# Moving the last group's routing, ranking and tile tables to earlier trips of the expert tile loop, with a second base buffer and a later pad wait

A Trainium2 kernel in raw Bass, reviewed for correctness before it was run.

## The reference

~~~python
import numpy as np
import jax
import jax.numpy as jnp
def _softmax(x, axis=-1):
    return jax.nn.softmax(x, axis=axis)
def _gelu(x):
    return jax.nn.gelu(x, approximate=True)
def _silu(x):
    return jax.nn.silu(x)
def _sigmoid(x):
    return jax.nn.sigmoid(x)
def _layernorm(x, axis=-1, eps=1e-05):
    m = jnp.mean(x, axis=axis, keepdims=True)
    v = jnp.var(x, axis=axis, keepdims=True)
    return (x - m) / jnp.sqrt(v + eps)
def _scatter_add(tgt, idx, src, axis=0):
    return tgt.at[idx].add(src)
def _segment_sum(src, seg, n):
    return jax.ops.segment_sum(src, seg, n)
kernel_name = 'mk_seq_postln_d1_jaxref_r8_343fdb'
def setup_inputs(seed: int=0):
    np.random.seed(seed)
    _w = jnp.asarray
    def _L0_attn_setup():
        import jax, jax.numpy as jnp
        import numpy as np
        NUM_HEADS = 16
        HIDDEN = 128
        HEAD_DIM = HIDDEN // NUM_HEADS
        B, L = (2, 256)
        key = jax.random.key(seed)
        ks = jax.random.split(key, 5)
        scale = 1.0 / np.sqrt(HIDDEN)
        return {'x': jax.random.normal(ks[0], (B, L, HIDDEN), dtype=jnp.float32), 'Wq': jax.random.normal(ks[1], (HIDDEN, HIDDEN), dtype=jnp.float32) * scale, 'Wk': jax.random.normal(ks[2], (HIDDEN, HIDDEN), dtype=jnp.float32) * scale, 'Wv': jax.random.normal(ks[3], (HIDDEN, HIDDEN), dtype=jnp.float32) * scale, 'Wo': jax.random.normal(ks[4], (HIDDEN, HIDDEN), dtype=jnp.float32) * scale}
    _L0_attn_in = _L0_attn_setup()
    def _L0_ffn_setup():
        import jax, jax.numpy as jnp
        import numpy as np
        B, L, D = (2, 128, 128)
        HID, E, K = (256, 8, 2)
        key = jax.random.key(seed)
        ks = jax.random.split(key, 4)
        std = 0.02
        return {'x': jax.random.normal(ks[0], (B, L, D), dtype=jnp.float32), 'router_scale': jnp.ones((D,), dtype=jnp.float32), 'router_w': jax.random.normal(ks[1], (D, E), dtype=jnp.float32) * std, 'gating_w': jax.random.normal(ks[2], (E, 2, HID, D), dtype=jnp.float32) * std, 'linear_w': jax.random.normal(ks[3], (E, HID, D), dtype=jnp.float32) * std, 'per_expert_scale': jnp.ones((E,), dtype=jnp.float32)}
    _L0_ffn_in = _L0_ffn_setup()
    _d = {'L0_attn_x': _L0_attn_in['x'], 'L0_attn_Wq': _L0_attn_in['Wq'], 'L0_attn_Wk': _L0_attn_in['Wk'], 'L0_attn_Wv': _L0_attn_in['Wv'], 'L0_attn_Wo': _L0_attn_in['Wo'], 'L0_ffn_router_scale': _L0_ffn_in['router_scale'], 'L0_ffn_router_w': _L0_ffn_in['router_w'], 'L0_ffn_gating_w': _L0_ffn_in['gating_w'], 'L0_ffn_linear_w': _L0_ffn_in['linear_w'], 'L0_ffn_per_expert_scale': _L0_ffn_in['per_expert_scale']}
    _x0 = _d['L0_attn_x']
    _d['L0_attn_x'] = jax.random.normal(jax.random.fold_in(jax.random.key(seed), 1), (1, 2048, 128), dtype=_x0.dtype)
    del _x0
    return _d
def reference(L0_attn_x, L0_attn_Wq, L0_attn_Wk, L0_attn_Wv, L0_attn_Wo, L0_ffn_router_scale, L0_ffn_router_w, L0_ffn_gating_w, L0_ffn_linear_w, L0_ffn_per_expert_scale):
    def _L0_attn_ref(x, Wq, Wk, Wv, Wo):
        import jax, jax.numpy as jnp
        import numpy as np
        NUM_HEADS = 16
        HIDDEN = 128
        HEAD_DIM = HIDDEN // NUM_HEADS
        B, L = (2, 256)
        b, l, _ = x.shape
        q = (x @ Wq.T).reshape(b, l, NUM_HEADS, HEAD_DIM)
        k = (x @ Wk.T).reshape(b, l, NUM_HEADS, HEAD_DIM)
        v = (x @ Wv.T).reshape(b, l, NUM_HEADS, HEAD_DIM)
        q = jax.nn.elu(q) + 1.0
        k = jax.nn.elu(k) + 1.0
        kv = jnp.einsum('blhd,blhe->blhde', k, v)
        kv_cumsum = jnp.cumsum(kv, axis=1)
        k_cumsum = jnp.cumsum(k, axis=1)
        out = jnp.einsum('blhd,blhde->blhe', q, kv_cumsum)
        normalizer = jnp.clip(jnp.einsum('blhd,blhd->blh', q, k_cumsum), 1e-06, None)
        out = out / normalizer[..., None]
        out = out.reshape(b, l, HIDDEN)
        return out @ Wo.T
    def _L0_ffn_ref(x, router_scale, router_w, gating_w, linear_w, per_expert_scale):
        import jax, jax.numpy as jnp
        import numpy as np
        B, L, D = (2, 128, 128)
        HID, E, K = (256, 8, 2)
        d = x.shape[-1]
        var = jnp.mean(jnp.square(x), axis=-1, keepdims=True)
        r_in = x * jax.lax.rsqrt(var + 1e-06)
        r_in = r_in * jax.lax.rsqrt(jnp.array(d, dtype=r_in.dtype)) * router_scale
        logits = jnp.dot(r_in, router_w).astype(jnp.float32)
        probs = jax.nn.softmax(logits, axis=-1)
        _, top_k_idx = jax.lax.top_k(logits, K)
        indicator = jax.nn.one_hot(top_k_idx, probs.shape[-1], dtype=probs.dtype)
        gate_weights = indicator.sum(axis=-2) * probs
        renorm = jnp.sum(gate_weights, axis=-1, keepdims=True)
        renorm = jnp.where(renorm > 0.0, renorm, 1.0)
        weights = probs / renorm
        top_k_w = jnp.take_along_axis(weights, top_k_idx, axis=-1)
        combine = jnp.einsum('blke,blk->ble', indicator, top_k_w)
        combine = combine * per_expert_scale
        gate0 = jnp.einsum('bld,ehd->bleh', x, gating_w[:, 0])
        gate1 = jnp.einsum('bld,ehd->bleh', x, gating_w[:, 1])
        act = jax.nn.gelu(gate0) * gate1
        out = jnp.einsum('bleh,ehd,ble->bld', act, linear_w, combine)
        return out.astype(x.dtype)
    x = L0_attn_x
    x = _layernorm(x + _L0_attn_ref(x, L0_attn_Wq, L0_attn_Wk, L0_attn_Wv, L0_attn_Wo), axis=-1)
    x = _layernorm(x + _L0_ffn_ref(x, L0_ffn_router_scale, L0_ffn_router_w, L0_ffn_gating_w, L0_ffn_linear_w, L0_ffn_per_expert_scale), axis=-1)
    return x
_drawn_inputs = setup_inputs
def setup_inputs(seed=0):
    import zlib
    import numpy as np
    out = dict(_drawn_inputs(seed))
    spreads = {'L0_ffn_router_scale': (1.0, 0.6), 'L0_ffn_per_expert_scale': (1.0, 0.6)}
    factors = {'L0_attn_Wq': 3.459,
     'L0_ffn_router_w': 8.0,
     'L0_ffn_gating_w': 8.0,
     'L0_ffn_linear_w': 8.0}
    for name, (base, spread) in spreads.items():
        noise = np.random.default_rng([zlib.crc32(name.encode()), seed]).standard_normal(out[name].shape)
        drawn = base * np.exp(spread * noise) if base else spread * noise
        out[name] = jnp.asarray(drawn.astype(out[name].dtype))
    for name, factor in factors.items():
        out[name] = (out[name] * factor).astype(out[name].dtype)
    return out
~~~

## The kernel before

This version passed the check below.

Parts that the change does not touch are left out, as marked.

~~~python
from contextlib import ExitStack
import concourse.bass as bass
from concourse import mybir
from concourse.alu_op_type import AluOpType as ALU
F32 = mybir.dt.float32
F32R = mybir.dt.float32r
BF16 = mybir.dt.bfloat16
I32 = mybir.dt.int32
U32 = mybir.dt.uint32
ACT = mybir.ActivationFunctionType
AX = mybir.AxisListType
P = 128
D = 128
T = 2048
CHUNKS = T // P
GROUP = 4
GROUPS = CHUNKS // GROUP
PAIR = 2
PAIRS = CHUNKS // PAIR
PE_PAIRS = (3, 5, 6, 7)
POOL_PAIRS = (1, 2, 4)
V_PAIR = PAIRS - 1
H, HD = 16, 8
HE = HD + 1
KV = H * HE * HD
HEADS = [(0, 6), (6, 12), (12, 16)]
E, K, HID = 8, 2, 256
HB = HID // P
REGION = T + P
SPARE = E * REGION
BUFS = 16
FULL = T * K // P
TILES = FULL + E - 1
QUOTA = [0]
for _chunks in (8, 12):
    QUOTA.append((_chunks * P * K - E * (P - 1) + P - 1) // P)
QUOTA.append(TILES)
PHASES = len(QUOTA) - 1
MOST = max(b - a for a, b in zip(QUOTA, QUOTA[1:]))
CUM0 = 4
POW_AT, ROWS_AT = 5, 7
NSPARE = TILES - FULL
PADS = E + NSPARE
ROW = D + 2
LN_EPS, RMS_EPS, DEN_MIN = 1e-5, 1e-6, 1e-6
BELOW = -3.0e38
CONST = {}
_at = 0
for _name, _n in (("tri", P), ("stri", P), ("ident", P), ("ones", P), ("block", H * HE), ("desc", GROUP * E),
                  ("tok", CHUNKS * K), ("ebase", E), ("tile", MOST), ("row", MOST), ("euler", GROUP), ("half", 2 * GROUP), ("pad", PADS)):
    CONST[_name] = (_at, _at + _n)
    _at += _n
NCONST = _at
class Steps:
    def __init__(self, eng, sem):
        self.eng, self.sem, self.base, self.n = eng, sem, 0, 0
    def start(self, base):
        self.base, self.n = base, 0
    def ready(self, last=0):
        self.eng.wait_ge(self.sem, self.base + self.n - last)
    def did(self, ins):
        ins.then_inc(self.sem, 1)
        self.n += 1
    def chain(self, ins):
        self.did(ins)
        self.ready()
def build(nc, xT, x, wqkv, wo, rw, rscale, pes, gate_w, lin_w, consts, out):
    zbuf = nc.dram_tensor("zbuf", (SPARE + NSPARE * P, ROW), F32, kind="Internal").ap()
    both = nc.dram_tensor("both", (K * T + PADS * P, D), F32, kind="Internal").ap()
    with ExitStack() as ctx:
        def sb(name, shape, dt=F32):
            return ctx.enter_context(nc.sbuf_tensor(name, shape, dt))
        def bank(name, shape):
            return ctx.enter_context(nc.psum_tensor(name, shape, F32))
        def sem(name):
            return ctx.enter_context(nc.semaphore(name))
        C = sb("C", [P, NCONST])
# ... lines 78 to 111 left out
        lgs = sb("lgs", [P, GROUP, E])
        ysum = sb("ysum", [P, CHUNKS])
        negm = sb("negm", [P, CHUNKS])
        ssq = sb("ssq", [P, CHUNKS])
        vare = sb("vare", [P, GROUPS, 2, GROUP])
        vrec = sb("vrec", [P, GROUP])
        vrel = sb("vrel", [P, GROUP])
        root = sb("root", [P, GROUPS, 2, GROUP])
        shift = sb("shift", [P, CHUNKS])
        R = {n: sb("r_" + n, [P, GROUP, E]) for n in ("eq1", "key1", "rest", "eq2", "key2")}
        R1 = {n: sb("r_" + n, [P, GROUP]) for n in ("m1", "k1", "m2", "k2", "gap", "dlog", "elog", "esum")}
        ind = sb("ind", [P, GROUP * E], BF16)
        stri_b = sb("stri_b", [P, P], BF16)
        ones_b = sb("ones_b", [P, P], BF16)
        ind12 = sb("ind12", [P, K, GROUP, E])
        R["ind1"], R["ind2"] = ind12[:, 0], ind12[:, 1]
        pe12 = sb("pe12", [P, K, GROUP, E])
        pe_of = sb("pe_of", [P, K, GROUP])
        w12 = sb("w12", [P, K, GROUP])
        base = sb("base", [P, E])
        pos12 = sb("pos12", [P, K, GROUP, E])
        slot = sb("slot", [P, GROUPS, K, GROUP], I32)
        cnt_i = sb("cnt_i", [P, E], I32)
        nt_i = sb("nt_i", [P, E], I32)
        nt_s = sb("nt_s", [P, E], I32)
        cum = [sb(f"cum{i}", [P, CUM0 + E]) for i in range(4)]
        mcum = sb("mcum", [P, E + 1])
        taken = sb("taken", [P, E])
        done_rows = sb("done_rows", [P, PHASES + 1, E + 1])
        moved = sb("moved", [P, E])
        skip0 = sb("skip0", [P, E])
        skip = sb("skip", [P, E])
        past = sb("past", [1, MOST, E])
        pskip = sb("pskip", [1, MOST, E])
        te_f = sb("te_f", [1, MOST])
        tr_f = sb("tr_f", [1, MOST])
        tile_e = sb("tile_e", [1, TILES], I32)
        tile_r = sb("tile_r", [1, TILES], I32)
        zin = sb("zin", [P, BUFS, ROW])
        zin_hi = sb("zin_hi", [P, 2, P], F32R)
        zin_lo = sb("zin_lo", [P, 2, P], F32R)
# ... lines 153 to 163 left out
        B = [bank(f"bank{i}", [P, 512]) for i in range(8)]
# ... lines 165 to 219 left out
        rank_done = sem("rank_done")
        rank_used = sem("rank_used")
        route_done = sem("route_done")
        wr0_loaded = sem("wr0_loaded")
        scattered = [sem(f"scattered{g}") for g in range(GROUPS)]
        rs_loaded = sem("rs_loaded")
        cnt_done = sem("cnt_done")
        table_done = sem("table_done")
        padded = sem("padded")
        zin_loaded = [sem(f"zin_loaded{j}") for j in range(BUFS)]
        zinTp_done = sem("zinTp_done")
# ... lines 231 to 257 left out
        dve_steps = sem("dve_steps")
        def is_last(g):
            return isinstance(g, int) and g == GROUPS - 1
        def z_of(c):
            return rows[:, c, 0, 0:D]
        def total_of(g):
            c = slice(PAIR * g, PAIR * g + PAIR)
            return sum_ps[g].rearrange("p (c d) -> p c d", d=D) if g in PE_PAIRS else s2[:, c, :]
        def exists(g, m):
            return not isinstance(g, int) or 0 <= GROUP * g + m < CHUNKS
# ... lines 268 to 277 left out
        def at(k):
            return slice(k, k + 1) if isinstance(k, int) else bass.ds(k, 1)
        def after(eng, signal, count):
            if not (isinstance(count, int) and count <= 0):
                eng.wait_ge(signal, count)
        def yout_ps(k):
            return B[6 + (k % 2 if k >= QUOTA[-2] else 0)][:, 0:D]
        def rank_of(g):
            return last_rank_ps if g == GROUPS - 1 else rank_ps
        def tiles(eng, *stages, beside=lambda k: None):
            for k in range(TILES + max(lag for lag, _ in stages)):
# ... lines 289 to 294 left out
        def _(sp):
# ... lines 296 to 311 left out
                e = slice(i * E // GROUP, (i + 1) * E // GROUP)
                sp.dma_start(w_g[:, e, :], gate_w.rearrange("p (e h) -> p e h", e=E)[:, e, :])\
                  .then_inc(wg_loaded[i], 16)
            sp.dma_start(w_l[:, :], lin_w).then_inc(wl_loaded, 16)
            for g in range(2, GROUPS):
                load(g)
            rows_at = [sp.alloc_register(f"tile_row{b}") for b in range(8)]
            def look_up(k):
                sp.reg_load(rows_at[k % 8], tile_r[0:1, k:k + 1])
            def fetch(k):
                b = k % BUFS
                at = sp.snap(rows_at[k % 8], min_val=0, max_val=SPARE + (NSPARE - 1) * P)
                if k >= BUFS:
                    sp.wait_ge(placed[b], 16 * (k // BUFS))
                sp.dma_start(zin[:, b, :], zbuf[bass.ds(at, P), :]).then_inc(zin_loaded[b], 16)
            def fetch_phase(p):
                ahead = range(QUOTA[p], min(QUOTA[p] + 8, QUOTA[p + 1]))
                sp.wait_ge(table_done, p + 1)
                for k in ahead:
                    look_up(k)
                for g in (range(0, 2), range(2, 3), range(3, 4))[p]:
                    sp.wait_ge(scattered[g], 16 * K * GROUP)
                for k in ahead:
                    fetch(k)
                for k in range(ahead.stop, QUOTA[p + 1]):
                    look_up(k)
                    fetch(k)
            fetch_phase(0)
            fetch_phase(1)
            sp.wait_ge(cnt_done, 1)
            sp.wait_ge(pads_done, 1)
            end = sp.alloc_register("rows_end")
            for e in range(E):
                sp.reg_load(end, cnt_i[0:1, e:e + 1])
                at = sp.snap(end, min_val=0, max_val=SPARE - P)
                sp.dma_start(zbuf[bass.ds(at, P), :], pads[:, e, :]).then_inc(padded, 16)
            sp.dma_start(zbuf[SPARE:, :].rearrange("(b p) r -> p b r", p=P), pads[:, E:, :]).then_inc(padded, 16)
            sp.wait_ge(padded, 16 * (E + 1))
            fetch_phase(2)
            for b in range(BUFS):
                sp.wait_ge(placed[b], 16 * ((TILES - b + BUFS - 1) // BUFS))
            for g in range(PAIRS):
                a = K * g * PAIR * P
                sp.dma_start(pl[:, g * PAIR:(g + 1) * PAIR, :, :].rearrange("p c k d -> p c (k d)"),
                             both[a:a + K * PAIR * P, :].rearrange("(c p k) d -> p c (k d)", p=P, k=K))\
                  .then_inc(pl_loaded[g], 16)
            for g in range(PAIRS):
                if g == V_PAIR:
                    sp.wait_ge(res_v_done, PAIR)
                else:
                    sp.wait_ge(res_done, PAIR * (g + 1))
                sp.dma_start(out[g * PAIR * P:(g + 1) * PAIR * P, :].rearrange("(c p) d -> p c d", p=P),
                             res[:, g * PAIR:(g + 1) * PAIR, :]).then_inc(stored, 16)
            sp.wait_ge(stored, 16 * PAIRS)
        @block.gpsimd
        def _(pool):
            pool.dma_start(w_r0[:, :], rw).then_inc(wr0_loaded, 16)
            pool.memset(v1[:, :, :], 1.0).then_inc(pool_set_up, 1)
# ... lines 370 to 393 left out
            def split_low(parts):
                for e in parts:
                    pool.wait_ge(w_hi_done, e + 1)
                    pool.tensor_tensor(w_lo[:, e, :], w_g[:, e, :], w_hi[:, e, :].bitcast(F32),
                                       ALU.subtract).then_inc(w_lo_done, 1)
            def step(g, m, route):
                low = GROUP * g + m - 4
                w_parts = range(2 * low, 2 * low + 2) if 0 <= low < E // 2 else ()
                if route == 0:
                    if g >= 2:
                        scatter(g - 2, (0,))
# ... lines 405 to 407 left out
                if w_parts:
                    split_low(w_parts)
                if route == 0 and g >= 2:
                    scatter(g - 2, (1,))
                if route == 2 and g >= 2:
                    scatter(g - 2, (2, 3))
            for m in range(-2, 2):
                step(0, m, None)
            for g in range(GROUPS):
                for m in range(2, 6):
                    step(g, m, m - 2 if g else None)
            last = GROUPS - 1
            scatter(last - 1, (0,))
            roots(last)
            scatter(last - 1, (1, 2, 3))
            def place(k):
                b = k % BUFS
                pool.wait_ge(yout_done, k + 1)
                pool.indirect_dma_start(
                    both, bass.IndirectOffsetOnAxis(ap=zin[:, b, D + 1:D + 2].bitcast(U32), axis=0),
                    yout[:, b, :], None).then_inc(placed[b], 16)
            for k in range(0, POW_AT):
                place(k)
            pool.wait_ge(dlog_done, GROUPS)
            pool.tensor_tensor(R1["elog"][:, :], const("euler"), R1["dlog"][:, :], ALU.pow).then_inc(elog_done, 1)
            for k in range(POW_AT, ROWS_AT):
                place(k)
            scatter(last)
            for k in range(ROWS_AT, TILES):
                place(k)
            def power(g):
# ... lines 439 to 451 left out
        def _(pe):
# ... lines 453 to 458 left out
            def prefix(g, m):
# ... lines 460 to 464 left out
                for b, (h0, h1) in enumerate(HEADS):
                    after(pe, pre_used, 3 * (n - 1) + b + 1 if not isinstance(g, int) or n else 0)
                    c0, c1 = h0 * HE * HD, h1 * HE * HD
                    pe.matmul(pre_ps[b][:, 0:c1 - c0], const("tri"), kv[:, s, c0:c1], start=True, stop=True)\
# ... lines 469 to 501 left out
            def turn_last_z():
# ... lines 503 to 506 left out
                t.then_inc(zTp_done, 1)
            def last_logits():
                pe.wait_ge(zT_done, GROUPS)
                for i in range(GROUP):
                    t = pe.matmul(last_lg_ps[:, E * i:E * i + E], zT[:, i, :], w_r[:, :], start=True, stop=True)
                t.then_inc(lg_done, 1)
            def ranks(g):
                pe.wait_ge(ind_done, g + 1)
                if g:
                    pe.wait_ge(rank_used, g)
                to = rank_of(g)
                pe.matmul(to, const("ones")[0:1, :],
                          base[0:1, :].unsqueeze(1).to_broadcast([1, GROUP + 1, E]), start=True, stop=False)
                n = GROUP * E
                pe.matmul(to[:, 0:n], stri_b[:, :], ind[:, :], start=False, stop=False)
# ... lines 522 to 530 left out
            pe.wait_ge(w_loaded, 16)
            def step(g, m, route):
                if route == 2:
                    if exists(g, m - 1):
                        prefix(g, m - 1)
                    if exists(g, m + 3):
                        project(g, m + 3)
                    pe.wait_ge(qT_done, GROUP * g + m if exists(g, m - 1) else CHUNKS)
                    turn_z(g - 1)
                    state(g, m - 1)
# ... lines 541 to 546 left out
                    return
                first = isinstance(g, int) and g == 0 and m == 1
                if exists(g, m + 3) and not first:
                    project(g, m + 3)
                if isinstance(g, int) and g == 0 and m == -1:
                    clear_state()
                if exists(g, m - 1):
# ... lines 554 to 558 left out
                if exists(g, m - 1):
                    state(g, m - 1)
                if route == 3:
                    ranks(g - 1)
                elif exists(g, m - 1):
                    inter(g, m - 1)
                if exists(g, m - 2):
                    if isinstance(g, int) and g == 0 and m == 2:
                        pe.wait_ge(set_up, 5)
                        pe.wait_ge(wr_loaded, 32)
                        pe.wait_ge(x_loaded, 16)
                    put_out(g, m - 2)
                if route == 3 and exists(g, m - 1):
                    pe.wait_ge(rank_used, g)
                    inter(g, m - 1)
            groups(pe, step)
# ... lines 575 to 593 left out
                pe.matmul(g, zin_lo[:, b % 2, :], hi, start=False, stop=True).then_inc(gate_done, 1)
                if k + 1 < TILES:
                    look_up(k + 1)
            def output(k, b):
                e = expert_of(k)
                pe.wait_ge(actT_done, k + 1)
                if k == QUOTA[-2]:
                    pe.wait_ge(rank_used, GROUPS)
                after(pe, yout_done, k if k <= QUOTA[-2] else k - 1)
                for h in range(HB):
                    mm = pe.matmul(yout_ps(k), actT[:, b % 2, h, :],
                                   w_l[:, bass.ds(e * (HB * D) + h * D, D)], start=(h == 0), stop=(h == HB - 1))
                mm.then_inc(yp_done, 1)
            def turn_act(k, b):
                pe.wait_ge(act_done, k + 1)
                for h in range(HB):
                    mm = pe.transpose(actT_ps[b % 2][:, h * P:(h + 1) * P], act[:, b % 2, h * P:(h + 1) * P],
                                      const("ident"))
                mm.then_inc(actTp_done, 1)
            def beside(k):
                if k == 3:
                    turn_last_z()
                if k == 5:
                    last_logits()
                if k == 8:
                    ranks(last)
            pe.wait_ge(w_lo_done, E)
            pe.wait_ge(wl_loaded, 16)
            pe.wait_ge(act_in, 3 * CHUNKS)
            pe.wait_ge(rank_used, last)
            look_up(0)
            tiles(pe, (0, turn_in), (1, gates), (3, output), (2, turn_act), beside=beside)
            pe.wait_ge(yout_done, TILES)
            for g in PE_PAIRS:
                c = slice(PAIR * g, PAIR * g + PAIR)
                pe.matmul(sum_ps[g], const("ident"), z_of(c),
                          start=True, stop=False)
            for g in PE_PAIRS:
                c = slice(PAIR * g, PAIR * g + PAIR)
                pe.wait_ge(pl_loaded[g], 16)
                pe.matmul(sum_ps[g], const("ident"), pl[:, c, 0, :], start=False, stop=False)
                pe.matmul(sum_ps[g], const("ident"), pl[:, c, 1, :], start=False, stop=True).then_inc(sum_done, 1)
        @block.scalar
        def _(ac):
            def inputs(g, m):
# ... lines 639 to 664 left out
            def spread(g, chunks=range(GROUP)):
                ac.wait_ge(negm_done, g + 2 if is_last(g) and GROUP - 1 in chunks else g + 1)
                for c in range(GROUP * g + chunks[0], GROUP * g + chunks[-1] + 1):
                    after(ac, ssq_done, c)
                    ac.activation(junk[:, :], y[:, c % (2 * GROUP), :], ACT.Square, bias=negm[:, c:c + 1],
                                  accum_out=ssq[:, c:c + 1]).then_inc(ssq_done, 1)
            def normalise(g, chunks=range(GROUP)):
                ac.wait_ge(shift_done, g + 1)
                ac.wait_ge(root_done, g + 1)
# ... lines 674 to 684 left out
            def copy_logits(g):
                ac.wait_ge(lg_done, g + 1)
                ac.copy(lgs[:, :, :].rearrange("p c e -> p (c e)"), last_lg_ps if is_last(g) else lg_ps)\
                  .then_inc(lgs_done, 1)
            def exp_logits(g):
# ... lines 690 to 696 left out
            ac.wait_ge(pool_set_up, 1)
            def step(g, m, route):
                if route == 1:
                    if exists(g, m - 1):
                        copy_qT(g, m - 1)
                    if exists(g, m - 2):
                        copy_oT(g, m - 2)
                    if exists(g, m + 3):
                        inputs(g, m + 3)
                    normalise(g - 1)
                elif route == 2:
                    if exists(g, m - 1):
                        copy_qT(g, m - 1)
# ... lines 710 to 713 left out
                    if exists(g, m - 2):
                        copy_oT(g, m - 2)
                else:
                    if exists(g, m + 3):
                        inputs(g, m + 3)
                    if exists(g, m - 1):
                        copy_qT(g, m - 1)
                    if exists(g, m - 2):
                        copy_oT(g, m - 2)
                if route == 0:
                    spread(g - 1)
                if route == 3 and is_last(g):
                    spread(g, (2,))
                if exists(g, m - 2):
                    copy_y(g, m - 2)
                if route == 2:
                    exp_logits(g - 1)
                    if is_last(g):
                        spread(g, (0, 1))
                if route == 3:
                    if is_last(g):
                        spread(g, (3,))
                if isinstance(g, int) and g == 0 and m >= 2:
                    split_weights(m - 2)
            groups(ac, step)
            last = GROUPS - 1
            ahead = range(GROUP // 2)
            ac.preload_act_table_set("gelu_apprx_tanh_and_others")
            def split_zin(k, b):
                ac.wait_ge(zinTp_done, k + 1)
                ac.copy(zin_hi[:, b % 2, :], zinT_ps[b % 2][:, 0:P]).then_inc(zin_hi_done, 1)
            def gelu_gate(k, b):
                ac.wait_ge(gate_done, k + 1)
                ac.activation(gelu[:, b % 2, :], gate_ps[b % 2][:, 0:HID], ACT.Gelu_apprx_tanh).then_inc(gelu_done, 1)
            def copy_actT(k, b):
                ac.wait_ge(actTp_done, k + 1)
                ac.copy(actT[:, b % 2, :, :].rearrange("p h t -> p (h t)"), actT_ps[b % 2][:, 0:HID])\
                  .then_inc(actT_done, 1)
            def beside(k):
                if k == 1:
                    normalise(last, ahead)
                if k == 4:
                    copy_last_zT()
                if k == 5:
                    copy_logits(last)
            tiles(ac, (0, split_zin), (1, gelu_gate), (2, copy_actT), beside=beside)
            for g in range(V_PAIR):
                ac.wait_ge(fshift_done, g + 1)
                ac.wait_ge(frs_done, g + 1)
                for j in range(PAIR):
                    i = PAIR * g + j
                    ac.activation(res[:, i, :], total_of(g)[:, j, :], ACT.Identity, bias=fshift[:, i:i + 1],
                                  scale=frs[:, i:i + 1]).then_inc(res_done, 1)
        @block.vector
        def _(ve):
            st = Steps(ve, dve_steps)
            for c in cum:
                st.did(ve.memset(c[:, :], 0.0))
            st.did(ve.memset(done_rows[:, :, :], 0.0))
            ve.memset(zero[:, :], 0.0).then_inc(set_up, 1)
            ve.wait_ge(c_loaded, 16)
            ve.tensor_copy(stri_b[:, :], const("stri")).then_inc(set_up, 1)
            ve.tensor_copy(ones_b[:, :], const("ones")).then_inc(set_up, 1)
            ve.tensor_copy(rows[:, :, :, D + 1].bitcast(I32),
# ... lines 778 to 781 left out
            ve.tensor_scalar(w_r[:, :], w_r0[:, :], w_rs[:, 0:1], None, ALU.mult).then_inc(set_up, 1)
            st.chain(ve.tensor_copy(base[:, :], const("ebase")))
            def heads(t, n=H):
                return t.rearrange("p (h e) -> p h e", e=HE)
# ... lines 786 to 792 left out
            def mask_state(g, m):
                n = GROUP * g + m
                if isinstance(g, int) and n < 1:
                    ve.wait_ge(state_zero, 1)
                else:
                    ve.wait_ge(state_done, n)
                after(ve, inter_done, n - 1)
# ... lines 800 to 844 left out
            def tt(out, a, b, op, last=0):
                st.ready(last)
                st.did(ve.tensor_tensor(out, a, b, op))
            def ts(out, a, s1, s2, op0, op1=None, last=0):
                st.ready(last)
                st.did(ve.tensor_scalar(out, a, s1, s2, op0) if op1 is None else
                       ve.tensor_scalar(out, a, s1, s2, op0, op1))
            def reduce(out, a, op, last=0):
                st.ready(last)
                st.did(ve.tensor_reduce(out, a, AX.X, op))
            def inverse(out, a, last=0):
                st.ready(last)
                st.did(ve.reciprocal(out, a))
            def copy(out, a, last=0):
                st.ready(last)
                st.did(ve.tensor_copy(out, a))
            desc = const("desc").rearrange("p (c e) -> p c e", e=E)
            A = {n: t[:, :, :] for n, t in R.items()} | {n: t[:, :] for n, t in R1.items()}
            def cols(g):
                return slice(GROUP * g, GROUP * g + GROUP)
            def mean(g, a, b):
                ve.wait_ge(y_used, GROUP * g + b)
                c = slice(GROUP * g + a, GROUP * g + b)
                ve.tensor_scalar(negm[:, c], ysum[:, c], -1.0 / D, None, ALU.mult).then_inc(negm_done, 1)
            def mean_and_variance(g, i):
                if i == 1:
                    mean(g, 0, GROUP)
                if i == 4:
                    ve.wait_ge(ssq_done, GROUP * g + GROUP)
# ... lines 874 to 878 left out
                if i == 7:
                    st.ready()
                    ve.tensor_scalar(vare[:, g, 1], vrel[:, :], D * RMS_EPS, None, ALU.add)\
                      .then_inc(vare_done, 1)
            def shifts_of(g):
                ve.wait_ge(root_done, g + 1)
                ve.wait_ge(negm_done, g + 2 if is_last(g) else g + 1)
                ve.tensor_tensor(shift[:, cols(g)], negm[:, cols(g)], root[:, g, 0], ALU.mult)\
                  .then_inc(shift_done, 1)
            def choose(g, i):
                logit = lgs[:, :, :]
                if i == 3:
# ... lines 891 to 898 left out
                if i == 6:
                    st.ready()
                    st.did(ve.scalar_tensor_tensor(out=A["rest"], in0=A["ind1"], scalar=BELOW, in1=logit,
                                                   op0=ALU.mult, op1=ALU.add))
                    reduce(A["m2"], A["rest"], ALU.max)
                if i == 7:
                    tt(A["eq2"], A["rest"], by_token(A["m2"]), ALU.is_equal)
                    tt(A["key2"], A["eq2"], desc, ALU.mult)
                if i == 8:
                    reduce(A["k2"], A["key2"], ALU.max)
                    tt(A["ind2"], desc, by_token(A["k2"]), ALU.is_equal)
                    tt(A["gap"], A["m2"], A["m1"], ALU.subtract, last=1)
                    st.ready(1)
                    ve.tensor_tensor(ind[:, :].rearrange("p (c e) -> p c e", e=E), A["ind1"], A["ind2"],
                                     ALU.add).then_inc(ind_done, 1)
                    st.ready()
                    ve.tensor_tensor(A["dlog"], A["gap"], root[:, g, 1], ALU.mult).then_inc(dlog_done, 1)
            def weigh_and_place(g, i):
                if i == 2:
                    ve.wait_ge(rank_done, g + 1)
                    ve.wait_ge(ind_done, g + 1)
                    tt(pos12[:, :, :, :],
                       by_rank(rank_of(g)[:, 0:GROUP * E].rearrange("p (c e) -> p c e", e=E)), ind12[:, :, :, :],
                       ALU.mult, last=1)
                    st.ready()
                    ve.tensor_copy(base[:, :], rank_of(g)[:, GROUP * E:]).then_inc(rank_used, 1)
                if i == 3:
                    ve.wait_ge(elog_done, g + 1)
                    ts(A["esum"], A["elog"], 1.0, None, ALU.add)
                    tt(pe12[:, :, :, :], pes_b[:, :].unsqueeze(1).unsqueeze(1).to_broadcast([P, K, GROUP, E]),
                       ind12[:, :, :, :], ALU.mult, last=1)
                if i == 4:
                    inverse(w12[:, 0], A["esum"], last=1)
                    reduce(pe_of[:, :, :], pe12[:, :, :, :], ALU.add, last=1)
                if i == 5:
                    tt(w12[:, 1], w12[:, 0], A["elog"], ALU.mult, last=1)
                if i == 6:
                    tt(rows[:, cols(g), :, D].rearrange("p c r -> p r c"), w12[:, :, :], pe_of[:, :, :], ALU.mult)
                if i == 7:
                    st.ready()
                    ve.tensor_reduce(slot[:, g], pos12[:, :, :, :], AX.X, ALU.max).then_inc(route_done, 1)
            behind = range(GROUP // 2, GROUP)
            def normalise_behind():
                g = GROUPS - 1
                ve.wait_ge(shift_done, GROUPS)
                for i in behind:
                    c = GROUP * g + i
                    ve.tensor_scalar(rows[:, c, :, 0:D],
                                     y[:, c % (2 * GROUP), :].unsqueeze(1).to_broadcast([P, K, D]),
                                     root[:, g, 0, i:i + 1], shift[:, c:c + 1], ALU.mult, ALU.add)\
                      .then_inc(v_z_done, 1)
            def centre(g, i):
                if i == 3:
                    shifts_of(g)
            def table(p, i):
                n = QUOTA[p + 1] - QUOTA[p]
                a, b = CONST["tile"]
                num_t = C[0:1, a:a + n]
                a, b = CONST["row"]
                num_r = C[0:1, a:a + n]
                mine = slice(QUOTA[p], QUOTA[p + 1])
                top = cum[3][:, CUM0:]
                if i == 0:
                    st.ready()
                    st.did(ve.scalar_tensor_tensor(out=nt_i[:, :], in0=base[:, :],
                                                   scalar=float(P - 1 if p == PHASES - 1 else 0), in1=const("ebase"),
                                                   op0=ALU.add, op1=ALU.subtract))
                    tt(moved[:, :], done_rows[:, p, 1:], done_rows[:, p, 0:E], ALU.subtract, last=1)
                    ts(nt_s[:, :], nt_i[:, :], P.bit_length() - 1, None, ALU.arith_shift_right, last=1)
                if i == 1:
                    st.ready()
                    st.did(ve.scalar_tensor_tensor(out=cum[0][:, CUM0:], in0=done_rows[:, p, 0:E], scalar=-1.0 / P,
                                                   in1=nt_s[:, :], op0=ALU.mult, op1=ALU.add))
                    ts(skip0[:, :], cum[0][:, CUM0:], float(-P), float(REGION), ALU.mult, ALU.add)
                    tt(cum[1][:, CUM0:], cum[0][:, CUM0:], cum[0][:, CUM0 - 1:-1], ALU.add, last=1)
                if i == 2:
                    tt(skip[:, :], skip0[:, :], moved[:, :], ALU.add, last=1)
                    tt(cum[2][:, CUM0:], cum[1][:, CUM0:], cum[1][:, CUM0 - 2:-2], ALU.add, last=1)
                    tt(cum[3][:, CUM0:], cum[2][:, CUM0:], cum[2][:, CUM0 - 4:-4], ALU.add)
                if i == 3:
                    tt(past[:, 0:n, :], top[0:1, :].unsqueeze(1).to_broadcast([1, n, E]),
                       num_t.unsqueeze(2).to_broadcast([1, n, E]), ALU.is_le)
                    ts(mcum[:, :], cum[3][:, CUM0 - 1:], float(n), None, ALU.min, last=1)
                if i == 4:
                    tt(pskip[:, 0:n, :], past[:, 0:n, :], skip[0:1, :].unsqueeze(1).to_broadcast([1, n, E]),
# ... lines 984 to 986 left out
                if i == 5:
                    reduce(tr_f[:, 0:n], pskip[:, 0:n, :], ALU.add, last=2)
                    ts(tile_e[:, mine], te_f[:, 0:n], float(E - 1), None, ALU.min, last=1)
                    st.ready(2)
                    st.did(ve.scalar_tensor_tensor(out=done_rows[:, p + 1, 0:E], in0=taken[:, :], scalar=float(P),
                                                   in1=done_rows[:, p, 0:E], op0=ALU.mult, op1=ALU.add))
                    st.ready(1)
                    ve.scalar_tensor_tensor(out=tile_r[:, mine], in0=num_r, scalar=done_rows[0:1, p, 0:1],
                                            in1=tr_f[:, 0:n], op0=ALU.add, op1=ALU.add).then_inc(table_done, 1)
            parts = (mean_and_variance, centre, choose, weigh_and_place)
            def step(g, m, route):
                def between(i):
                    if route == 2 and i == 5 and is_last(g):
                        mean(g, 0, GROUP - 1)
                    if route is not None:
                        parts[route](g - 1, i)
                    if route == 1 and is_last(g) and i >= 3:
                        table(0, i - 3)
                if exists(g, m - 1):
                    attend(g, m - 1, between)
                else:
                    if exists(g, m + 2):
                        features(g, m + 2)
                    if isinstance(g, int) and g == 0 and m == 0:
                        mask_state(0, 0)
                    for i in range(9):
                        if route == 3 and i == 2:
                            mean(g, GROUP - 1, GROUP)
                        if route == 3 and i == 5:
                            mean_and_variance(g, 4)
                        if route == 3 and i == 6:
                            mean_and_variance(g, 5)
                            mean_and_variance(g, 6)
                            mean_and_variance(g, 7)
                        between(i)
            groups(ve, step)
            last = GROUPS - 1
            def beside(k):
                if k == 0:
                    shifts_of(last)
                    normalise_behind()
                if k in (1, 2, 3):
                    table(1, 2 * k - 2)
                    table(1, 2 * k - 1)
                if k in (5, 6, 7):
                    choose(last, 2 * k - 7)
                    choose(last, 2 * k - 6)
                if k in (9, 10, 11):
                    weigh_and_place(last, 2 * k - 16)
                    weigh_and_place(last, 2 * k - 15)
                if k == 11:
                    ve.wait_ge(rank_used, GROUPS)
                    ve.tensor_copy(cnt_i[:, :], base[:, :]).then_inc(cnt_done, 1)
                if 11 <= k < 17:
                    table(2, k - 11)
            def rest_zin(k, b):
                ve.wait_ge(zin_hi_done, k + 1)
                ve.tensor_tensor(zin_lo[:, b % 2, :], zinT_ps[b % 2][:, 0:P], zin_hi[:, b % 2, :].bitcast(F32),
                                 ALU.subtract).then_inc(zin_lo_done, 1)
            def activate(k, b):
                ve.wait_ge(gelu_done, k + 1)
                ve.scalar_tensor_tensor(out=act[:, b % 2, :], in0=gelu[:, b % 2, :], scalar=zin[:, b, D:D + 1],
                                        in1=gate_ps[b % 2][:, HID:2 * HID], op0=ALU.mult, op1=ALU.mult)\
                  .then_inc(act_done, 1)
            def take(k, b):
                ve.wait_ge(yp_done, k + 1)
                ve.tensor_copy(yout[:, b, :], yout_ps(k)).then_inc(yout_done, 1)
            tiles(ve, (0, rest_zin), (3, take), (1, activate), beside=beside)
            ve.wait_ge(v_z_done, GROUP // 2)
            ve.wait_ge(z_done, CHUNKS - GROUP // 2)
            def total(g):
                c = slice(PAIR * g, PAIR * g + PAIR)
                if g in POOL_PAIRS:
                    ve.wait_ge(s1_done, POOL_PAIRS.index(g) + 1)
                else:
                    ve.wait_ge(pl_loaded[g], 16)
                    ve.tensor_tensor(s1[:, c, :], pl[:, c, 0, :], pl[:, c, 1, :], ALU.add).then_inc(s1v_done, 1)
                    ve.wait_ge(s1v_done, sum(h not in PE_PAIRS + POOL_PAIRS for h in range(g + 1)))
                ve.tensor_tensor(s2[:, c, :], s1[:, c, :], z_of(c), ALU.add).then_inc(s2_done, 1)
            def statistics(g):
                if g in PE_PAIRS:
                    ve.wait_ge(sum_done, PE_PAIRS.index(g) + 1)
                else:
                    ve.wait_ge(s2_done, sum(h not in PE_PAIRS for h in range(g + 1)))
                for j in range(PAIR):
# ... lines 1072 to 1085 left out
            for g in range(PAIRS + 2):
                if g < PAIRS and g not in PE_PAIRS:
                    total(g)
                if 1 <= g <= PAIRS:
# ... lines 1090 to 1101 left out
def constants():
# ... lines 1103 to 1113 left out
    put("desc", np.tile(E - np.arange(E), GROUP)[None, :])
# ... lines 1115 to 1122 left out
def kernel(**inputs):
# ... lines 1124 to 1143 left out
    args = [nc.dram_tensor("in_" + k, v.shape, F32, kind="ExternalInput").ap() for k, v in arrays.items()]
    out = nc.dram_tensor("out_0", (T, D), F32, kind="ExternalOutput").ap()
# ... lines 1146 to 1149 left out
~~~

## The change

The last token group is routed beside the expert tile loop, and its rows gate the fetch of the third phase of tiles. The change pulls that chain forward: normalising, logits, choice, ranks and weights are done by trip 7 instead of trip 11, and the third table is finished by trip 14. `POW_AT` and `ROWS_AT` drop to 1 and 3, so the Pool engine computes the power and scatters the last rows earlier. `base2` takes the last ranks, the second table is spread between the routing steps, and SP's wait on the pad stores moves behind the table look-ups.

~~~diff
--- before.py
+++ after.py
@@ -37,9 +37,9 @@
 QUOTA.append(TILES)
 PHASES = len(QUOTA) - 1
 MOST = max(b - a for a, b in zip(QUOTA, QUOTA[1:]))
 CUM0 = 4
-POW_AT, ROWS_AT = 5, 7
+POW_AT, ROWS_AT = 1, 3
 NSPARE = TILES - FULL
 PADS = E + NSPARE
 ROW = D + 2
 LN_EPS, RMS_EPS, DEN_MIN = 1e-5, 1e-6, 1e-6
@@ -128,8 +128,9 @@
         pe12 = sb("pe12", [P, K, GROUP, E])
         pe_of = sb("pe_of", [P, K, GROUP])
         w12 = sb("w12", [P, K, GROUP])
         base = sb("base", [P, E])
+        base2 = sb("base2", [P, E])
         pos12 = sb("pos12", [P, K, GROUP, E])
         slot = sb("slot", [P, GROUPS, K, GROUP], I32)
         cnt_i = sb("cnt_i", [P, E], I32)
         nt_i = sb("nt_i", [P, E], I32)
@@ -328,8 +329,10 @@
                 ahead = range(QUOTA[p], min(QUOTA[p] + 8, QUOTA[p + 1]))
                 sp.wait_ge(table_done, p + 1)
                 for k in ahead:
                     look_up(k)
+                if p == PHASES - 1:
+                    sp.wait_ge(padded, 16 * (E + 1))
                 for g in (range(0, 2), range(2, 3), range(3, 4))[p]:
                     sp.wait_ge(scattered[g], 16 * K * GROUP)
                 for k in ahead:
                     fetch(k)
@@ -345,9 +348,8 @@
                 sp.reg_load(end, cnt_i[0:1, e:e + 1])
                 at = sp.snap(end, min_val=0, max_val=SPARE - P)
                 sp.dma_start(zbuf[bass.ds(at, P), :], pads[:, e, :]).then_inc(padded, 16)
             sp.dma_start(zbuf[SPARE:, :].rearrange("(b p) r -> p b r", p=P), pads[:, E:, :]).then_inc(padded, 16)
-            sp.wait_ge(padded, 16 * (E + 1))
             fetch_phase(2)
             for b in range(BUFS):
                 sp.wait_ge(placed[b], 16 * ((TILES - b + BUFS - 1) // BUFS))
             for g in range(PAIRS):
@@ -610,13 +612,13 @@
                     mm = pe.transpose(actT_ps[b % 2][:, h * P:(h + 1) * P], act[:, b % 2, h * P:(h + 1) * P],
                                       const("ident"))
                 mm.then_inc(actTp_done, 1)
             def beside(k):
-                if k == 3:
+                if k == 1:
                     turn_last_z()
+                if k == 2:
+                    last_logits()
                 if k == 5:
-                    last_logits()
-                if k == 8:
                     ranks(last)
             pe.wait_ge(w_lo_done, E)
             pe.wait_ge(wl_loaded, 16)
             pe.wait_ge(act_in, 3 * CHUNKS)
@@ -749,13 +751,13 @@
                 ac.wait_ge(actTp_done, k + 1)
                 ac.copy(actT[:, b % 2, :, :].rearrange("p h t -> p (h t)"), actT_ps[b % 2][:, 0:HID])\
                   .then_inc(actT_done, 1)
             def beside(k):
+                if k == 0:
+                    normalise(last, ahead)
                 if k == 1:
-                    normalise(last, ahead)
-                if k == 4:
                     copy_last_zT()
-                if k == 5:
+                if k == 2:
                     copy_logits(last)
             tiles(ac, (0, split_zin), (1, gelu_gate), (2, copy_actT), beside=beside)
             for g in range(V_PAIR):
                 ac.wait_ge(fshift_done, g + 1)
@@ -920,9 +922,9 @@
                     tt(pos12[:, :, :, :],
                        by_rank(rank_of(g)[:, 0:GROUP * E].rearrange("p (c e) -> p c e", e=E)), ind12[:, :, :, :],
                        ALU.mult, last=1)
                     st.ready()
-                    ve.tensor_copy(base[:, :], rank_of(g)[:, GROUP * E:]).then_inc(rank_used, 1)
+                    ve.tensor_copy((base2 if is_last(g) else base)[:, :], rank_of(g)[:, GROUP * E:]).then_inc(rank_used, 1)
                 if i == 3:
                     ve.wait_ge(elog_done, g + 1)
                     ts(A["esum"], A["elog"], 1.0, None, ALU.add)
                     tt(pe12[:, :, :, :], pes_b[:, :].unsqueeze(1).unsqueeze(1).to_broadcast([P, K, GROUP, E]),
@@ -959,9 +961,9 @@
                 mine = slice(QUOTA[p], QUOTA[p + 1])
                 top = cum[3][:, CUM0:]
                 if i == 0:
                     st.ready()
-                    st.did(ve.scalar_tensor_tensor(out=nt_i[:, :], in0=base[:, :],
+                    st.did(ve.scalar_tensor_tensor(out=nt_i[:, :], in0=(base2 if p == PHASES - 1 else base)[:, :],
                                                    scalar=float(P - 1 if p == PHASES - 1 else 0), in1=const("ebase"),
                                                    op0=ALU.add, op1=ALU.subtract))
                     tt(moved[:, :], done_rows[:, p, 1:], done_rows[:, p, 0:E], ALU.subtract, last=1)
                     ts(nt_s[:, :], nt_i[:, :], P.bit_length() - 1, None, ALU.arith_shift_right, last=1)
@@ -1009,37 +1011,35 @@
                         features(g, m + 2)
                     if isinstance(g, int) and g == 0 and m == 0:
                         mask_state(0, 0)
                     for i in range(9):
-                        if route == 3 and i == 2:
-                            mean(g, GROUP - 1, GROUP)
-                        if route == 3 and i == 5:
-                            mean_and_variance(g, 4)
-                        if route == 3 and i == 6:
-                            mean_and_variance(g, 5)
-                            mean_and_variance(g, 6)
-                            mean_and_variance(g, 7)
                         between(i)
+                    if route == 3:
+                        mean(g, GROUP - 1, GROUP)
+                        for i in (4, 5, 6, 7):
+                            mean_and_variance(g, i)
             groups(ve, step)
             last = GROUPS - 1
             def beside(k):
-                if k == 0:
+                if k == 1:
                     shifts_of(last)
                     normalise_behind()
-                if k in (1, 2, 3):
-                    table(1, 2 * k - 2)
-                    table(1, 2 * k - 1)
-                if k in (5, 6, 7):
-                    choose(last, 2 * k - 7)
-                    choose(last, 2 * k - 6)
-                if k in (9, 10, 11):
-                    weigh_and_place(last, 2 * k - 16)
-                    weigh_and_place(last, 2 * k - 15)
-                if k == 11:
+                if k in (3, 4):
+                    choose(last, 3 * k - 6)
+                    choose(last, 3 * k - 5)
+                    choose(last, 3 * k - 4)
+                if k in (6, 7):
+                    weigh_and_place(last, 3 * k - 16)
+                    weigh_and_place(last, 3 * k - 15)
+                    weigh_and_place(last, 3 * k - 14)
+                if k == 7:
                     ve.wait_ge(rank_used, GROUPS)
-                    ve.tensor_copy(cnt_i[:, :], base[:, :]).then_inc(cnt_done, 1)
-                if 11 <= k < 17:
-                    table(2, k - 11)
+                    ve.tensor_copy(cnt_i[:, :], base2[:, :]).then_inc(cnt_done, 1)
+                if k in (2, 5, 8):
+                    table(1, 2 * (k // 3))
+                    table(1, 2 * (k // 3) + 1)
+                if 9 <= k < 15:
+                    table(2, k - 9)
             def rest_zin(k, b):
                 ve.wait_ge(zin_hi_done, k + 1)
                 ve.tensor_tensor(zin_lo[:, b % 2, :], zinT_ps[b % 2][:, 0:P], zin_hi[:, b % 2, :].bitcast(F32),
                                  ALU.subtract).then_inc(zin_lo_done, 1)
~~~

## The check

The check is the build for the chip, then a run in the instruction-level simulator with its race detector on. The run must end, and the outputs must be finite and agree with the reference within bounds. The ways it can end:

A. it passes
B. a data race: two accesses to the same memory (SBUF, PSUM or DRAM) that nothing orders, a PSUM bank conflict among them
C. a semaphore race: a wait that different increments can meet, or an increment or clear that is not ordered with a wait and can change what the wait sees
D. deadlock or hang: instructions wait on each other for ever, whether the build finds the cycle, the simulator stops, or the run times out
E. NaN or inf turns up in an output or on the way
F. wrong values: finite, but they differ from the reference by more than the check allows
G. a read of memory that was never written or still holds another tile's data, or an access out of bounds
H. the build refuses the kernel: no space, an operand or instruction that the hardware rules do not allow, or a check of the builder such as low-precision accumulation
I. the chip stops the program with an error

## The review, before the run

**Trip numbers.** `QUOTA` is [0, 9, 17, 39]. Tiles 0–8 need table 0, tiles 9–16 need table 1, and tiles 17–38 need table 2 plus the last scatter. The body of `tiles` is not shown, so each result below is taken with `beside(k)` both after and before the stages of trip k.

**Last group's shifts (least trust).** ACT now runs `normalise(last, ahead)` in `beside(0)`. It opens with `ac.wait_ge(shift_done, g + 1)`, which is 4. During the groups, `centre` runs `shifts_of(g)` for groups 0, 1 and 2 only, so `shift_done` stands at 3. The fourth increment comes from `shifts_of(last)`, which the change moved on DVE from `k == 0` to `k == 1`.

- With `beside` after the stages, ACT issues `split_zin(0)` and then waits for `shift_done` 4.
- DVE issues `rest_zin(0)` and has nothing in `beside(0)`. It then enters trip 1 with `rest_zin(1)`, which waits for `zin_hi_done` 2.
- Only `split_zin(1)` supplies that increment, and it stands behind ACT's blocked `normalise`. DVE never reaches `shifts_of(last)`.
- With `beside` first, ACT blocks before `split_zin(0)`. DVE blocks in `rest_zin(0)`, again ahead of its `beside(1)`.

Both placements close the cycle. The old order was sound: DVE made the shifts at 0 and ACT used them at 1. No other code increments `shift_done` or `zin_hi_done`. The Trainium skill, "Trainium Architecture — The Big Picture", says that each engine follows its own instruction stream and that they synchronise only through semaphores. Nothing can therefore step over the blocked wait.

The other engines then stop too. PE waits for the last z in `turn_last_z`. Pool waits for `yout_done` 1 in `place(0)`. SP waits for `table_done` 2.

**Rest of the new schedule, ignoring that cycle.**
- The index arithmetic covers every part once and in order. `choose` runs 3–5 and 6–8 at trips 3 and 4. `weigh_and_place` runs 2–4 and 5–7 at trips 6 and 7. `table(1)` runs 0–5 over trips 2, 5 and 8. `table(2)` runs 0–5 at trips 9–14.
- `table_done` reaches 2 at trip 8, before `rest_zin(9)`. It reaches 3 at trip 14, before tile 17.
- `ranks(last)` at PE trip 5 needs `ind_done` 4 from DVE trip 4, and DVE needs `rank_done` at trip 6. That order holds.
- Pool's `pow` needs `place(0)` (take at trip 3) and `dlog_done` 4 (trip 4). DVE needs `elog_done` at trip 6.
- `scatter(last)` needs `place(2)` (take at trip 5) and the routes of trip 7. Of the `place` calls, `fetch(16)` needs only `place(0)`.

**Buffers.** `base2` is written by the last `weigh_and_place`, with `rank_used` incremented. It is read after `ve.wait_ge(rank_used, GROUPS)` by `cnt_i` and later by `table(2, 0)`. `table(1, 0)` reads the old `base` at trip 2. PE's read of `base` in `ranks(last)` no longer meets a later write. No unwritten read was found.

**`Steps` waits across interleaved blocks.** `last=1` excuses only the newest counted step. With choose steps in between, `table(1, 2)` waits for more of its own inputs, not fewer. `weigh_and_place(last, 2)` likewise covers `ind2`.

**Pads.** The wait for 16 × 9 = 144 on `padded` now follows the look-ups but still precedes every phase-2 fetch. The look-ups read only `tile_r`.

**Variance of the last group.** Moving `mean` and `mean_and_variance` after the loop delays `negm_done` and `vare_done`. The route-3 parts concern group 2 and wait for neither. Pool's `roots(last)` already stood behind a scatter of group 2.

**Numerics, shapes, space.** The arithmetic is unchanged. `base2` adds 32 bytes per partition.

Chances: A 4%, B 3%, C 1%, D 89%, E 0.5%, F 1%, G 0.5%, H 0.5%, I 0.5%.

Forecast: D

## The result

The version deadlocked.

~~~text
DeadlockException: Deadlock detected!
simulate(): machine quiescent with 7 timeline(s) still parked — deadlock:
  core 0 I-1379: parked on SemWait { wait: SyncWait { sync_type: semaphore, id: 141, ant_name: Some("z_done"), wait_mode: sem_ge_imm, wait_value: Some(14), wait_reg: None }, receive_overhead_ns: 12 }
  core 0 I-167: parked on SemWait { wait: SyncWait { sync_type: semaphore, id: 160, ant_name: Some("table_done"), wait_mode: sem_ge_imm, wait_value: Some(2), wait_reg: None }, receive_overhead_ns: 0 }
  core 0 I-3197: parked on SemWait { wait: SyncWait { sync_type: semaphore, id: 140, ant_name: Some("shift_done"), wait_mode: sem_ge_imm, wait_value: Some(4), wait_reg: None }, receive_overhead_ns: 4 }
  core 0 I-4159: parked on SemWait { wait: SyncWait { sync_type: semaphore, id: 181, ant_name: Some("zin_hi_done"), wait_mode: sem_ge_imm, wait_value: Some(2), wait_reg: None }, receive_overhead_ns: 7 }
  core 0 I-4161: parked on DeviceAcquire { device: Engine { engine: DVE, component: WAIT_STAGE }, role: OTHER, parts: DeviceParts { mask: 65535, mode: 0 } }
  core 0 I-4163: parked on DeviceAcquire { device: Engine { engine: DVE, component: WAIT_STAGE }, role: OTHER, parts: DeviceParts { mask: 65535, mode: 0 } }
  core 0 I-700: parked on SemWait { wait: SyncWait { sync_type: semaphore, id: 189, ant_name: Some("yout_done"), wait_mode: sem_ge_imm, wait_value: Some(1), wait_reg: None }, receive_overhead_ns: 8 }
  Core 0: DVE waits for ACT, ACT waits for DVE.
  Core 0: DVE is stuck at I-4159 (TensorTensor, kernel.py:1044): zin_hi_done (Sem181) is 1 and must be >= 2. ACT I-3201 (TensorCopy, kernel.py:746) would add 1, but comes 3 instructions after I-3197, where ACT is stuck; 37 more instructions would add to it.
  Core 0: ACT is stuck at I-3197 (EventSemaphore, just before kernel.py:678): shift_done (Sem140) is 3 and must be >= 4. DVE I-4164 (TensorTensor, kernel.py:888) would add 1, but comes 3 instructions after I-4159, where DVE is stuck.
  Core 0: PE is stuck at I-1379 (EventSemaphore, just before kernel.py:508): z_done (Sem141) is 12 and must be >= 14. ACT I-3198 (Activation, kernel.py:678) would add 1, but comes 1 instruction after I-3197, where ACT is stuck; 1 more instruction would add to it.
  Core 0: SP is stuck at I-167 (TensorLoad, kernel.py:321): table_done (Sem160) is 1 and must be >= 2. DVE I-4295 (TensorScalarPtr, kernel.py:996) would add 1, but comes 70 instructions after I-4159, where DVE is stuck; 1 more instruction would add to it.
[cut]
~~~

## The repair

A later version passed the same check. Against the failing version:

~~~diff
--- before.py
+++ after.py
@@ -1014,19 +1014,19 @@
                     for i in range(9):
                         between(i)
                     if route == 3:
                         mean(g, GROUP - 1, GROUP)
                         for i in (4, 5, 6, 7):
                             mean_and_variance(g, i)
             groups(ve, step)
             last = GROUPS - 1
             def beside(k):
-                if k == 1:
+                if k == 0:
                     shifts_of(last)
                     normalise_behind()
                 if k in (3, 4):
                     choose(last, 3 * k - 6)
                     choose(last, 3 * k - 5)
                     choose(last, 3 * k - 4)
                 if k in (6, 7):
                     weigh_and_place(last, 3 * k - 16)
                     weigh_and_place(last, 3 * k - 15)
~~~

## Why

**The fault.** The change swapped the trips of a producer and its consumer on two engines. On ACT, `normalise(last, ahead)` moved from `beside(1)` to `beside(0)`. It begins with `ac.wait_ge(shift_done, g + 1)`, which is 4 for the last group. On DVE, `shifts_of(last)`, which makes the fourth increment of `shift_done`, moved from `beside(0)` to `beside(1)`. The groups before the loop raise `shift_done` only to 3, once each for groups 0, 1 and 2 through `centre`.

**The two streams, in code order.**

- ACT: `split_zin(0)`, then the `shift_done` wait of `beside(0)`, then `split_zin(1)`.
- DVE: `rest_zin(0)`, an empty `beside(0)`, then `rest_zin(1)`, then `shifts_of(last)` in `beside(1)`.

The body of `tiles` is left out, but the message shows that the lag-0 stage of a trip comes before its `beside` on ACT and DVE. `zin_hi_done` is 1, so `split_zin(0)` ran before ACT stopped. DVE I-4164, which would raise `shift_done`, comes after I-4159, where DVE is stuck.

**The cycle.** ACT I-3197 stands before I-3201, and I-3201 would raise `zin_hi_done` to 2. There are 39 tiles and one increment has been made, so 38 remain: I-3201 and the "37 more instructions". I-3201 is therefore `split_zin(1)`. DVE I-4159 waits for `zin_hi_done` 2, which is `rest_zin(1)`, and it stands before I-4164. So DVE waits for an increment that ACT holds behind I-3197, and ACT waits for an increment that DVE holds behind I-4159.

**The followers.**

- PE waits for `z_done` 14 in `turn_last_z`. Groups 0 to 2 gave 12, and the two chunks in `ahead` would give the rest, behind ACT's wait.
- SP waits for `table_done` 2, for its second fetch phase. That increment stands 70 instructions after DVE's stuck one.
- The wait for `yout_done` 1 matches `place(0)` on Pool. `take` on DVE supplies that increment, at lag 3.

**The repair.** One line changes: DVE's `if k == 1:` becomes `if k == 0:`. DVE then runs `rest_zin(0)`, whose wait is met by the `split_zin(0)` that stands ahead of ACT's wait, and goes on to `shifts_of(last)`. Its own waits on `root_done` and `negm_done` do not need the ACT code behind I-3197. `shift_done` reaches 4, ACT passes `normalise`, and `split_zin(1)` releases `rest_zin(1)`. This cures the fault: the missing order is restored, and no wait is weakened or removed.

**What is unrelated.** The repair leaves `base2`, the new `POW_AT` and `ROWS_AT`, the moved wait on `padded`, the mean and variance after the loop, and the new trips of `choose`, `weigh_and_place` and `table` as they were. The repaired version passed with all of them, so none causes this failure by itself.

**Not settled.** The message does not say which instructions I-4161 and I-4163 are. Both are parked for DVE's wait stage behind the stuck one and play no part in the cycle. Putting ACT's `normalise` back in `beside(1)` might also break the cycle, but that was not run. No timing is shown, so whether the earlier schedule is faster is unknown.

## On a chip

A chip would very likely hang too, until the execute times out, because two in-order instruction streams each hold the increment that the other waits for. This rests on the code's semaphore waits and on the Trainium skill's "Debugging Trainium Hangs", which lists an unsatisfiable set of semaphore waits among the usual causes of a hang. No chip run is shown.

## The review in hindsight

The review named the cycle, its two semaphores and the letter before the run. The deciding step was a count: `centre` makes the shifts of "groups 0, 1 and 2 only, so `shift_done` stands at 3". It then followed both engines from there: "Only `split_zin(1)` supplies that increment, and it stands behind ACT's blocked `normalise`."

With the body of `tiles` left out, it tried `beside` both after and before the stages and found a cycle either way. The value 1 in `zin_hi_done` rules out the second placement. The engines it expected to stop behind the cycle also stopped where it said: PE in `turn_last_z`, Pool on `yout_done` 1 and SP on `table_done` 2.

It checked the rest of the schedule apart from that cycle and raised no objection to it. The repaired version kept all of that and passed.

## What to carry to other kernels

When work is moved between trips of a loop that several engines run in step, list for each wait that moved, or whose increment moved, the trip of the wait and of its increment on the other engine, before and after the change. A consumer moved one trip earlier and its producer one trip later can close a cycle through an ordinary per-trip handshake that nobody edited. Count the semaphore's value on entry to the loop, then walk both streams in code order up to the first wait that it does not meet.
